# A change to a kernel

A Trainium2 kernel in Tile for eight cores. Each change is traced through the code before it is run; then its result is given, and at the end why.

## The kernel

This version passes the check below.

~~~python
import math
from contextlib import ExitStack
import concourse.bass as bass
import concourse.masks as masks
from concourse import mybir
from concourse.libnrt import PhysicalAddress, get_dma_mask_from_physical, logical_to_physical_core_id
AX = ("core_a", "core_b", "hbm")
BF = mybir.dt.bfloat16
F32 = mybir.dt.float32
I16 = mybir.dt.int16
A = mybir.AluOpType
ACTF = mybir.ActivationFunctionType
XAX = mybir.AxisListType.X
ET = mybir.EngineType
H = 512
KT = 4
F1 = 1248
F2 = 1376
CH = 344
S7 = math.sqrt(7.0)
EPS = 1e-5
GROUP = [list(range(8))]
def input_shard_spec():
    return {"L0_attn_hidden_states": (None, AX, None)}
def kernel(tc, ins, outs):
    nc = tc.nc
    out = outs[0]
    x_d = ins["L0_attn_hidden_states"]
    V, S, G, P = nc.vector, nc.scalar, nc.gpsimd, nc.tensor
    def after(later, earlier):
        tc.add_manual_dep(
            later.ins, earlier.ins.name,
            mybir.DependencyInfo(mybir.DependencyClass.Sync, mybir.DependencyReason.DATA),
            reason="order",
        )
    with ExitStack() as es:
        wp = es.enter_context(tc.sbuf_pool(name="wp", bufs=1))
        sp = es.enter_context(tc.sbuf_pool(name="sp", bufs=1))
        rot = es.enter_context(tc.sbuf_pool(name="rot", bufs=3))
        tip = es.enter_context(tc.sbuf_pool(name="tip", bufs=4))
        work = es.enter_context(tc.psum_pool(name="work", bufs=4))
        accp = es.enter_context(tc.psum_pool(name="accp", bufs=2))
        d2p = es.enter_context(tc.psum_pool(name="d2p", bufs=2))
        es.enter_context(tc.manual_schedule(engines={ET.PE, ET.Activation, ET.DVE, ET.SP, ET.Pool}))
        def wt(shape, dt, name):
            return wp.tile(shape, dt, name=name)
        def st(shape, name, dt=F32):
            return sp.tile(shape, dt, name=name)
        SH = F2 * H // 8
        SHF = SH // 128
        xb = wt([128, 2, H], BF, "xb")
        shard = wt([128, 3, SHF], BF, "shard")
        gnat = wt([128, H], BF, "gnat")
        unat = wt([128, H], BF, "unat")
        lnat = wt([128, 4, 128], BF, "lnat")
        fnat = wt([128, 4, 768], BF, "fnat")
        tb = st([128, 2], "tb")
        V.memset(tb[:], 0.0)
        S.activation(tb[:, 1:2], tb[:, 0:1], ACTF.Silu)
        first = nc.sync.dma_start(out=xb[:, 0, :], in_=x_d[0, :, :])
        nc.scalar.dma_start(out=xb[:, 1, :], in_=x_d[1, :, :])
        for arm in tc.SwitchCoreId([ET.Activation], n=128):
            r = int(arm.logical) % 8
            for i, k in enumerate(("L0_ffn_w_gate", "L0_ffn_w_up", "L0_ffn_w_down")):
                nc.scalar.dma_start(
                    out=shard[:, i, :],
                    in_=ins[k][:, :].flatten()[r * SH : (r + 1) * SH].rearrange("(p f) -> p f", p=128),
                )
        after(nc.sync.dma_start(out=gnat[:], in_=ins["L0_attn_gate_w"][:, :]), first)
        nc.sync.dma_start(out=unat[:], in_=ins["L0_attn_up_w"][:, :])
        f_src = ins["L0_attn_fuse_weight"].rearrange("(h p a) s g -> h p a (s g)", h=2, a=2)
        nc.sync.dma_start(out=fnat[:, 0:2, :], in_=f_src[0])
        wz = wt([128, 512], BF, "wz")
        V.memset(wz[:].bitcast(F32), 0.0)
        ones = st([128, 128], "ones")
        V.memset(ones[:], 1.0)
        ident = st([128, 128], "ident", BF)
        masks.make_identity(nc, ident[:])
        mhalf = st([128, 2], "mhalf")
        G.memset(mhalf[:], -0.5)
        ecst = st([128, 6], "ecst")
        G.memset(ecst[:], math.e)
        lp = st([128, 1], "lp", BF)
        disc = st([128, 6], "disc", BF)
        G.dma_start(out=disc[:], in_=ins["L0_attn_discount_factor"][:].partition_broadcast(128))
        G.dma_start(out=lp[:], in_=ins["L0_attn_local_point"].rearrange("(p o) -> p o", o=1))
        ones_b = st([128, 2], "ones_b", BF)
        V.memset(ones_b[:], 1.0)
        def ptile():
            return work.tile([128, KT, 128], BF, name="pt", tag="w")
        gtT = wt([128, KT, 128], BF, "gtT")
        upT = wt([128, KT, 128], BF, "upT")
        def gu_tr(src):
            pt = ptile()
            for k in range(KT):
                P.transpose(pt[:, k, :], src[:, 128 * k : 128 * k + 128], ident[:])
            return pt
        warm = work.tile([128, 512], F32, name="warm", tag="w")
        def warmup(n):
            for _ in range(n):
                P.matmul(warm[:], lhsT=wz[:, 0:128], rhs=wz[:], start=True, stop=True)
        warmup(8)
        P.matmul(warm[:, 0:160], lhsT=wz[:, 0:128], rhs=wz[:, 0:160], start=True, stop=True)
        allp = st([128, 8, 6], "allp")
        with tc.collective(replica_groups=GROUP, shared_outs=[allp[:]], sems=1) as cc:
            stt = st([128, 2, 6], "stt")
            mv = st([128, 2, 2], "mv")
            ve = st([128, 2], "ve")
            rstd = st([128, 2], "rstd")
            rm = st([128, 6], "rm")
            cm = st([128, 6], "cm")
            lpf = st([128, 1], "lpf")
            junk = wt([128, H], BF, "junk")
            part = st([128, 6], "part")
            G.memset(part[:], 0.0)
            junk2 = wt([128, SHF], BF, "junk2")
            absw = wt([128, 2, SHF], BF, "absw")
            pss = d2p.tile([128, 2], F32, name="pss", tag="d2")
            sa = st([128, 2], "sa")
            xn = wt([128, 2, H], BF, "xn")
            def abs_dev(t):
                S.activation(
                    junk[:], xb[:, t, :], ACTF.Abs, scale=-1.0, bias=mv[:, t, 0:1], accum_out=sa[:, t : t + 1]
                )
            def eps_pow(t):
                V.tensor_scalar(ve[:, t : t + 1], mv[:, t, 1:2], EPS, None, A.add)
                G.tensor_tensor(rstd[:, t : t + 1], ve[:, t : t + 1], mhalf[:, t : t + 1], A.pow)
            def abs_act(i, a, b, c):
                S.activation(junk2[:, a:b], shard[:, i, a:b], ACTF.Abs, accum_out=part[:, c : c + 1])
            def abs_pe(i, a, b, c):
                n = b - a
                op = V.tensor_scalar(
                    absw[:, c, 0:n].bitcast(I16), shard[:, i, a:b].bitcast(I16), 0x7FFF, None, A.bitwise_and
                )
                full = list(range(0, n - n % 128, 128))
                for k in full[:1] + [n - n % 128] * (n % 128 > 0) + full[1:]:
                    m = min(128, n - k)
                    P.matmul(
                        pss[0:m, c : c + 1], lhsT=absw[:, c, k : k + m], rhs=ones_b[:, 0:1],
                        start=k == 0, stop=k == full[-1],
                    )
                return op
            V.bn_stats(out=stt[:, 0, :], in_=xb[:, 0, :])
            V.bn_aggr(out=mv[:, 0, :], in_=stt[:, 0, :])
            abs_dev(0)
            V.bn_stats(out=stt[:, 1, :], in_=xb[:, 1, :])
            eps_pow(0)
            V.bn_aggr(out=mv[:, 1, :], in_=stt[:, 1, :])
            V.tensor_scalar(rm[:, 0:1], disc[:, 0:1], -1.0, None, A.mult)
            abs_act(0, 0, SHF, 0)
            abs_pe(1, 0, SHF, 0)
            eps_pow(1)
            abs_act(2, 0, SHF - 384, 4)
            V.tensor_tensor(rm[:, 1:6], disc[:, 0:5], disc[:, 1:6], A.subtract)
            V.tensor_copy(lpf[:], lp[:])
            mid = abs_pe(2, SHF - 384, SHF, 1)
            for t in range(2):
                V.tensor_scalar(
                    xn[:, t, :], xb[:, t, :], mv[:, t, 0:1], rstd[:, t : t + 1], A.subtract, A.mult
                )
            S.copy(part[:, 2:6:3], pss[:])
            after(nc.sync.dma_start(
                out=lnat[:], in_=ins["L0_attn_local_approx_output"].rearrange("(p a) s -> p a s", a=4)
            ), mid)
            nc.sync.dma_start(out=fnat[:, 2:4, :], in_=f_src[1])
            cc.remote_dma_broadcast_einops(allp[:], part[:], remote_sem=cc.sems[0], repeat="R p f -> S p R f")
            cc.wait_inc(cc.sems[0], 16, acquire=[allp[:]])
        G.tensor_tensor(cm[:], ecst[:], rm[:], A.pow)
        sc3 = st([128, 3], "sc3", BF)
        for i, k in enumerate(("L0_ffn_s_gate", "L0_ffn_s_up", "L0_ffn_s_down")):
            G.dma_start(out=sc3[:, i : i + 1], in_=ins[k][:].partition_broadcast(128))
        xnT = wt([128, KT, 256], BF, "xnT")
        fT = {(h, g): wt([128, 2, 256], BF, "fT%d%d" % (h, g)) for h in range(2) for g in (0, 2, 4)}
        laoT = wt([128, H], BF, "laoT")
        fv = fnat[:].rearrange("p a (s g) -> p a g s", g=6)
        pts = {}
        def lao_tr():
            pts["l"] = pt = ptile()
            for a in range(4):
                P.transpose(pt[:, a, :], lnat[:, a, :], ident[:])
        def lao_cp():
            S.copy(laoT[:].rearrange("s (p a) -> s a p", a=4), pts["l"][:])
        def fuse_tr(h, g):
            pts[h, g] = pt = ptile()
            for i in range(4):
                P.transpose(pt[:, i, :], fv[:, 2 * h + i % 2, g + i // 2, :], ident[:])
        def fuse_cp(h, g):
            S.copy(
                fT[h, g][:].rearrange("s g (p a) -> s g a p", a=2),
                pts[h, g][:].rearrange("s (g a) p -> s g a p", a=2),
            )
        def xn_tr(t):
            pt = ptile()
            for k in range(KT):
                P.transpose(pt[:, k, :], xn[:, t, 128 * k : 128 * k + 128], ident[:])
            V.tensor_copy(xnT[:, :, 128 * t : 128 * t + 128], pt[:])
        S.copy(gtT[:], gu_tr(gnat)[:])
        xn_tr(0)
        xn_tr(1)
        S.copy(upT[:], gu_tr(unat)[:])
        abs_dev(1)
        ga = d2p.tile([128, 256], F32, name="ga", tag="d2")
        ua = work.tile([128, 256], F32, name="ua", tag="w")
        for dst, w in ((ga, gtT), (ua, upT)):
            for t in range(2):
                for k in range(KT):
                    P.matmul(
                        dst[:, 128 * t : 128 * t + 128], lhsT=w[:, k, :], rhs=xnT[:, k, 128 * t : 128 * t + 128],
                        start=k == 0, stop=k == KT - 1,
                    )
        beta = st([128, 2], "beta")
        qsx = st([128, 2], "qsx")
        tot = st([128, 3], "tot")
        dl = wt([128, 256], F32, "dl")
        psw = work.tile([128, 48], F32, name="psw", tag="w")
        P.matmul(psw[:], lhsT=ones[:], rhs=allp[:].rearrange("p r c -> p (r c)"), start=True, stop=True)
        f1g = wt([128, KT, F1], BF, "f1g")
        f1u = wt([128, KT, F1], BF, "f1u")
        f1d = wt([128, 10, H], BF, "f1d")
        f2g = wt([128, KT, F2], BF, "f2g")
        f2u = wt([128, KT, F2], BF, "f2u")
        f2d = wt([128, 11, H], BF, "f2d")
        qb = wt([128, 2, 1408], BF, "qb")
        qT = wt([128, 2, 11, 128], BF, "qT")
        T = nc.sync.dma_start_transpose
        for a, b in ((0, 688), (688, 1376)):
            for w, k in ((f2g, "L0_ffn_w_gate"), (f2u, "L0_ffn_w_up")):
                T(out=w[:, :, a:b], in_=ins[k][a:b, :])
        T(out=f1g[:], in_=ins["L0_attn_ffn_gate_w"][:, :])
        T(out=f1u[:], in_=ins["L0_attn_ffn_up_w"][:, :])
        T(out=f1d[:, 0:5, :], in_=ins["L0_attn_ffn_down_w"][:, 0:640])
        beta = st([128, 2], "beta")
        qsx = st([128, 2], "qsx")
        tot = st([128, 3], "tot")
        dl = wt([128, 256], F32, "dl")
        dk = wt([128, 256], F32, "dk")
        tm = wt([128, 7, 256], BF, "tm")
        xqi = wt([128, 2, H], I16, "xqi")
        xq = wt([128, 2, H], BF, "xq")
        xqT = wt([128, KT, 256], BF, "xqT")
        wm = st([128, 3], "wm")
        rs = st([128, 3], "rs")
        gcuc = st([128, 2, 2], "gcuc")
        gc, uc = gcuc[:, 0, :], gcuc[:, 1, :]
        auc = st([128, 2], "auc")
        def power(m):
            V.scalar_tensor_tensor(
                tm[:, m + 1, :], tm[:, m, :], cm[:, m : m + 1], (dk if m == 4 else dl)[:], A.mult, A.mult
            )
        acc = [[p.tile([128, 256], F32, name="acc%d" % t, tag=tag) for p, tag in ((accp, "acc"), (d2p, "d2"))] for t in range(2)]
        def attn(g, h):
            w = laoT[:, 256 * h : 256 * h + 256] if g == 0 else fT[h, (g - 1) & ~1][:, (g - 1) & 1, :]
            for t in range(2):
                P.matmul(acc[t][h][:], lhsT=tm[:, g, 128 * t : 128 * t + 128], rhs=w, start=g == 1, stop=g == 6)
        keep = wt([128, 256], F32, "keep")
        V.tensor_scalar(dl[:], ga[:], lpf[:], None, A.subtract)
        V.scalar_tensor_tensor(beta[:], sa[:], 1.0 / H, rstd[:], A.mult, A.mult)
        V.tensor_scalar(qsx[:], beta[:], EPS, None, A.add)
        V.tensor_reduce(tot[:], psw[:].rearrange("p (r c q) -> p c r q", c=3, q=2), mybir.AxisListType.XY, A.add)
        S.copy(tm[:, 0, :], ua[:])
        power(0)
        V.tensor_scalar(wm[:], tot[:], 1.0 / (F2 * H), None, A.mult)
        V.reciprocal(qsx[:], qsx[:])
        fuse_tr(0, 0)
        fuse_cp(0, 0)
        fuse_tr(0, 2)
        fuse_cp(0, 2)
        S.activation(keep[:], dl[:], ACTF.Abs)
        power(1)
        V.tensor_scalar(rs[:], wm[:], EPS, None, A.add)
        V.scalar_tensor_tensor(qsx[:], qsx[:], S7, rstd[:], A.mult, A.mult)
        G.tensor_scalar(xqi[:, 0, :], xb[:, 0, :], mv[:, 0, 0:1], qsx[:, 0:1], A.subtract, A.mult)
        power(2)
        V.reciprocal(rs[:], rs[:])
        V.tensor_scalar(xqi[:, 1, :], xb[:, 1, :], mv[:, 1, 0:1], qsx[:, 1:2], A.subtract, A.mult)
        power(3)
        V.scalar_tensor_tensor(dk[:], keep[:], 2.5, dl[:], A.is_le, A.mult)
        V.tensor_scalar(xq[:, 1, :], xqi[:, 1, :], -8.0, 7.0, A.max, A.min)
        power(4)
        V.tensor_scalar(xq[:, 0, :], xqi[:, 0, :], -8.0, 7.0, A.max, A.min)
        fuse_tr(0, 4)
        lao_tr()
        fuse_tr(1, 0)
        fuse_cp(1, 0)
        fuse_cp(0, 4)
        attn(1, 0)
        fuse_tr(1, 2)
        fuse_cp(1, 2)
        lao_cp()
        attn(2, 0)
        attn(3, 0)
        attn(1, 1)
        attn(2, 1)
        attn(4, 0)
        G.tensor_tensor(wm[:], wm[:], sc3[:], A.mult)
        G.tensor_scalar(gc, beta[:], wm[:, 0:1], None, A.mult)
        G.tensor_scalar(uc, beta[:], wm[:, 1:2], None, A.mult)
        def ternA(w, i, act=False):
            n = w.shape[1] * w.shape[2]
            tmp = tip.tile([128, 1536], I16, name="ti")
            tv = tmp[:, 0:n].rearrange("p (a b) -> p a b", a=w.shape[1])
            if act:
                S.activation(tv, w, ACTF.Copy, scale=rs[:, i : i + 1])
            else:
                V.tensor_scalar(tv, w, rs[:, i : i + 1], None, A.mult)
            return tv
        def ternB(w, tv):
            V.tensor_scalar(w, tv, -1.0, 1.0, A.max, A.min)
        def tern2(w, i, c, act=(False, False)):
            ws = [w[:, :, CH * j : CH * j + CH] for j in (c, c + 1)]
            tv = [ternA(x, i, y) for x, y in zip(ws, act)]
            for x, y in zip(ws, tv):
                ternB(x, y)
        s2 = wt([128, 2, F2], F32, "s2")
        def f2mm(w, c, t):
            ps = work.tile([128, 512], F32, name="ps2", tag="w")
            for k in range(KT):
                P.matmul(
                    ps[:, 0:CH], lhsT=xqT[:, k, 128 * t : 128 * t + 128], rhs=w[:, k, CH * c : CH * c + CH],
                    start=k == 0, stop=k == KT - 1,
                )
            return ps
        def xq_tr(t):
            pt = ptile()
            for k in range(KT):
                P.transpose(pt[:, k, :], xq[:, t, 128 * k : 128 * k + 128], ident[:])
            S.copy(xqT[:, :, 128 * t : 128 * t + 128], pt[:])
        attn(3, 1)
        fuse_tr(1, 4)
        xq_tr(1)
        fuse_cp(1, 4)
        attn(4, 1)
        xq_tr(0)
        attn(5, 0)
        attn(0, 0)
        attn(0, 1)
        attn(5, 1)
        rr = {}
        def gate_relu(c):
            for t in range(2):
                ps = f2mm(f2g, c, t)
                rr[c, t] = rot.tile([128, CH], F32, name="r2", bufs=6)
                S.activation(rr[c, t][:], ps[:, 0:CH], ACTF.Relu, scale=gc[:, t : t + 1])
        def gate_sq(c, pool=False):
            for t in range(2):
                dst, r = s2[:, t, CH * c : CH * c + CH], rr[c, t]
                if pool:
                    G.tensor_tensor(dst, r[:], r[:], A.mult)
                else:
                    S.activation(dst, r[:], ACTF.Square)
        G.memset(qb[:, :, 640:672], 0.0)
        oscl = st([128, 2], "oscl")
        mx = st([128, 2, 3], "mx")
        gam = st([128, 2], "gam")
        qs = st([128, 2], "qs")
        def up(c):
            cs = slice(CH * c, CH * c + CH)
            for t in range(2):
                ps = f2mm(f2u, c, t)
                V.tensor_tensor(s2[:, t, cs], ps[:, 0:CH], s2[:, t, cs], A.mult)
        def absmax(c0, c1, i):
            V.tensor_reduce(
                mx[:, :, i], s2[:, :, CH * c0 : CH * c1], XAX, A.max, apply_absolute_value=True
            )
        g0, g1 = f2g[:, :, 0:CH], f2g[:, :, CH : 2 * CH]
        ti0 = ternA(g0, 0)
        ternB(g0, ti0)
        power(5)
        ti1 = ternA(g1, 0)
        ternB(g1, ti1)
        gate_relu(0)
        for h in range(2):
            attn(6, h)
        gate_sq(0, pool=True)
        tern2(f2u, 1, 0)
        gate_relu(1)
        gate_sq(1)
        tern2(f2g, 0, 2)
        up(0)
        up(1)
        tern2(f2u, 1, 2, act=(True, False))
        absmax(0, 2, 0)
        gate_relu(2)
        gate_relu(3)
        gate_sq(2)
        gate_sq(3, pool=True)
        V.scalar_tensor_tensor(auc[:], uc, -1.0, uc, A.mult, A.max)
        up(2)
        absmax(2, 3, 1)
        up(3)
        absmax(3, 4, 2)
        V.tensor_reduce(gam[:], mx[:], XAX, A.max)
        V.tensor_tensor(gam[:], gam[:], auc[:], A.mult)
        V.tensor_scalar(qs[:], gam[:], EPS, None, A.add)
        V.reciprocal(qs[:], qs[:])
        V.scalar_tensor_tensor(qs[:], qs[:], 127.0, uc, A.mult, A.mult)
        V.tensor_scalar(oscl[:], gam[:], wm[:, 2:3], 1.0 / 127.0, A.mult, A.mult)
        qi = [rot.tile([128, F2], I16, name="qi") for t in range(2)]
        def quantA(t, a, b):
            V.tensor_scalar(qi[t][:, a:b], s2[:, t, a:b], qs[:, t : t + 1], None, A.mult)
        def quantB(t):
            V.tensor_scalar(qb[:, t, 0:640], qi[t][:, 0:640], -128.0, 127.0, A.max, A.min)
            V.tensor_scalar(qb[:, t, 672:1408], qi[t][:, 640:F2], -128.0, 127.0, A.max, A.min)
        accs = [wt([128, H], F32, "accs%d" % t) for t in range(2)]
        h1 = wt([128, 10, 256], BF, "h1")
        def f2tern(a, b, act=False):
            return f2d[:, a:b, :], ternA(f2d[:, a:b, :], 2, act=act)
        def f1mm(w, i):
            ps = work.tile([128, 2, 256], F32, name="ps1", tag="w")
            for j in range(2):
                a = 128 * (2 * i + j)
                a = a if 2 * i + j < 5 else a - 32
                for k in range(KT):
                    P.matmul(ps[:, j, :], lhsT=w[:, k, a : a + 128], rhs=xnT[:, k, :], start=k == 0, stop=k == KT - 1)
            return ps
        sg = []
        for i in range(5):
            ps = f1mm(f1g, i)
            sg.append(rot.tile([128, 2, 256], F32, name="sg", bufs=5))
            S.activation(sg[i][:], ps[:], ACTF.Silu)
            if i == 1:
                S.activation(qi[1][:, 0:688], s2[:, 1, 0:688], ACTF.Copy, scale=qs[:, 1:2])
        quantA(0, 0, F2)
        quantB(0)
        quantA(1, 688, F2)
        quantB(1)
        T(out=f2d[:, 0:5, :], in_=ins["L0_ffn_w_down"][:, 0:640])
        T(out=qT[:, 0, :, :], in_=qb[:, 0, :])
        T(out=f2d[:, 5:11, :], in_=ins["L0_ffn_w_down"][:, 608:F2])
        T(out=f1d[:, 5:10, :], in_=ins["L0_attn_ffn_down_w"][:, 608:F1])
        T(out=qT[:, 1, :, :], in_=qb[:, 1, :])
        for i in range(5):
            ps = f1mm(f1u, i)
            V.tensor_tensor(h1[:, 2 * i : 2 * i + 2, :], ps[:], sg[i][:], A.mult)
            if i == 2:
                V.memset(h1[0:32, 5, :], 0.0)
                q0, q1 = f2tern(0, 2, True), f2tern(2, 5)
                ternB(*q1)
                ternB(*q0)
            if i < 2:
                for h in range(2):
                    S.copy(accs[i][:, 256 * h : 256 * h + 256], acc[i][h][:])
                G.tensor_tensor(accs[i][:], accs[i][:], xb[:, i, :], A.add)
        pieces = [(0, 0, 256), (0, 256, 512), (1, 0, 256), (1, 256, 512)]
        ev = []
        for i, (t, lo, hi) in enumerate(pieces):
            e = wt([128, 8, hi - lo], BF, "ev%d" % i)
            G.memset(e[:, 1:8, :].bitcast(F32), 0.0)
            ev.append(e)
        fin = []
        def f1down(i, j0, j1):
            t, lo, hi = pieces[i]
            if j0 == 0:
                fin.append(work.tile([128, hi - lo], F32, name="fin%d" % i, tag="w"))
            for j in range(j0, j1):
                P.matmul(
                    fin[i][:], lhsT=h1[:, j, 128 * t : 128 * t + 128], rhs=f1d[:, j, lo:hi],
                    start=j == 0, stop=j == 9,
                )
        def ffn2down(dst, t, lo, hi, j0=0, j1=11):
            for j in range(j0, j1):
                P.matmul(dst, lhsT=qT[:, t, j, :], rhs=f2d[:, j, lo:hi], start=j == 0, stop=j == 10)
        with tc.collective(replica_groups=GROUP, shared_outs=[e[:, 1:8, :] for e in ev], sems=len(pieces)) as cc:
            def send(i, own):
                e, sem = ev[i], cc.sems[i]
                t, lo, hi = pieces[i]
                for arm in tc.SwitchCoreId([ET.Pool, ET.SP], n=128):
                    lg = int(arm.logical)
                    r = lg % 8
                    mine = arm.pa.phys
                    def phys(rank):
                        return logical_to_physical_core_id(lg - r + rank, arm.node_id_4, trn_type="TRN2")
                    if r != 0:
                        pa = PhysicalAddress.from_phys(phys(0), node_id=arm.node_id_4)
                        cc.remote_dma(
                            e[:, r, :], e[:, 0, :], remote_sem=sem, pid=pa.pnc, routing_id=pa.rid,
                            dma_engine_mask=get_dma_mask_from_physical(mine, phys(0)),
                        )
                    else:
                        for k in own:
                            ot, a, b = pieces[k]
                            nc.sync.dma_start(out=out[ot, 0:128, a:b], in_=ev[k][:, 0, :])
                        if i == 0:
                            cc.wait_entry_barrier(synchronizes=[x[:, 1:8, :] for x in ev])
                        n = sum(bin(get_dma_mask_from_physical(phys(k), mine)).count("1") for k in range(1, 8))
                        cc.wait_inc(sem, n, acquire=[e[:, 1:8, :]])
                        nc.sync.dma_start(
                            out=out[t, 128:1024, lo:hi].rearrange("(r p) f -> p r f", p=128), in_=e[:, 1:8, :]
                        )
            def combine(src, t, lo, hi):
                V.scalar_tensor_tensor(
                    accs[t][:, lo:hi], src, oscl[:, t : t + 1], accs[t][:, lo:hi], A.mult, A.add
                )
            def add(dst, i):
                t, lo, hi = pieces[i]
                V.tensor_tensor(dst, fin[i][:], accs[t][:, lo:hi], A.add)
            for i in range(4):
                f1down(i, 0, 5)
            dh = [d2p.tile([128, 256], F32, name="dh%d" % i, tag="d2") for i in range(2)]
            for i in range(2):
                ffn2down(dh[i][:], *pieces[i], 0, 5)
            q1 = f2tern(7, 9, True)
            ternB(*f2tern(5, 7))
            q2 = f2tern(9, 11)
            ternB(*q1)
            ternB(*q2)
            for j in (5, 7, 9):
                for i in range(2):
                    ffn2down(dh[i][:], *pieces[i], j, j + 2)
            for i in range(2):
                combine(dh[i][:], *pieces[i])
            for i in range(2):
                f1down(i, 5, 10)
                add(ev[i][:, 0, :], i)
            send(0, (0, 1))
            for i in range(2, 4):
                t, lo, hi = pieces[i]
                f1down(i, 5, 10)
                add(accs[t][:, lo:hi], i)
            dh.append(accp.tile([128, 256], F32, name="dh2", tag="acc"))
            dh += [p.tile([128, 128], F32, name="dh3", tag=tag) for p, tag in ((d2p, "d2"), (accp, "acc"))]
            for d, i, a, b in ((dh[2], 2, 0, 256), (dh[3], 3, 0, 128), (dh[4], 3, 128, 256)):
                t, base, _ = pieces[i]
                cs = slice(base + a, base + b)
                ffn2down(d[:], t, cs.start, cs.stop)
                V.scalar_tensor_tensor(
                    ev[i][:, 0, a:b], d[:], oscl[:, t : t + 1], accs[t][:, cs], A.mult, A.add
                )
                if a == 0 and b < 256:
                    continue
                send(i - 1, (i,))
            send(3, ())
~~~

## The check

Each version is built for the chip and then run in the instruction-level simulator with its race detector on. The run must end, and the outputs must be finite and agree with the reference within bounds. A version can fail by a data race, a semaphore race, a deadlock, NaN or inf, wrong values, a read of memory that it has not written, or a refusal by the build. The simulator fills memory that was never written with NaN and refuses most reads of bytes that still belong to an earlier tile. Tile gives a tile its slot at its first write; tiles of one tag take their slots in the order in which the code first writes them, while other ready work may be reordered; a deadlock over slots is found when the kernel is built.

## Change 1, to the kernel above

~~~diff
--- before.py
+++ after.py
@@ -70,6 +70,9 @@
         nc.sync.dma_start(out=unat[:], in_=ins["L0_attn_up_w"][:, :])
         f_src = ins["L0_attn_fuse_weight"].rearrange("(h p a) s g -> h p a (s g)", h=2, a=2)
         nc.sync.dma_start(out=fnat[:, 0:2, :], in_=f_src[0])
+        sc3 = st([128, 3], "sc3", BF)
+        for i, k in enumerate(("L0_ffn_s_gate", "L0_ffn_s_up", "L0_ffn_s_down")):
+            nc.sync.dma_start(out=sc3[:, i : i + 1], in_=ins[k][:].partition_broadcast(128))
         wz = wt([128, 512], BF, "wz")
         V.memset(wz[:].bitcast(F32), 0.0)
         ones = st([128, 128], "ones")
@@ -166,9 +169,6 @@
             cc.remote_dma_broadcast_einops(allp[:], part[:], remote_sem=cc.sems[0], repeat="R p f -> S p R f")
             cc.wait_inc(cc.sems[0], 16, acquire=[allp[:]])
         G.tensor_tensor(cm[:], ecst[:], rm[:], A.pow)
-        sc3 = st([128, 3], "sc3", BF)
-        for i, k in enumerate(("L0_ffn_s_gate", "L0_ffn_s_up", "L0_ffn_s_down")):
-            G.dma_start(out=sc3[:, i : i + 1], in_=ins[k][:].partition_broadcast(128))
         xnT = wt([128, KT, 256], BF, "xnT")
         fT = {(h, g): wt([128, 2, 256], BF, "fT%d%d" % (h, g)) for h in range(2) for g in (0, 2, 4)}
         laoT = wt([128, H], BF, "laoT")
@@ -179,7 +179,7 @@
             for a in range(4):
                 P.transpose(pt[:, a, :], lnat[:, a, :], ident[:])
         def lao_cp():
-            S.copy(laoT[:].rearrange("s (p a) -> s a p", a=4), pts["l"][:])
+            V.tensor_copy(laoT[:].rearrange("s (p a) -> s a p", a=4), pts["l"][:])
         def fuse_tr(h, g):
             pts[h, g] = pt = ptile()
             for i in range(4):
@@ -202,6 +202,8 @@
         ga = d2p.tile([128, 256], F32, name="ga", tag="d2")
         ua = work.tile([128, 256], F32, name="ua", tag="w")
         for dst, w in ((ga, gtT), (ua, upT)):
+            if dst is ua:
+                fuse_tr(0, 0)
             for t in range(2):
                 for k in range(KT):
                     P.matmul(
@@ -244,40 +246,42 @@
         gc, uc = gcuc[:, 0, :], gcuc[:, 1, :]
         auc = st([128, 2], "auc")
         def power(m):
-            V.scalar_tensor_tensor(
-                tm[:, m + 1, :], tm[:, m, :], cm[:, m : m + 1], (dk if m == 4 else dl)[:], A.mult, A.mult
-            )
+            V.scalar_tensor_tensor(tm[:, m + 1, :], tm[:, m, :], cm[:, m : m + 1], dl[:], A.mult, A.mult)
+        dkc = wt([128, 256], F32, "dkc")
+        dlc = wt([128, 256], F32, "dlc")
         acc = [[p.tile([128, 256], F32, name="acc%d" % t, tag=tag) for p, tag in ((accp, "acc"), (d2p, "d2"))] for t in range(2)]
         def attn(g, h):
             w = laoT[:, 256 * h : 256 * h + 256] if g == 0 else fT[h, (g - 1) & ~1][:, (g - 1) & 1, :]
             for t in range(2):
                 P.matmul(acc[t][h][:], lhsT=tm[:, g, 128 * t : 128 * t + 128], rhs=w, start=g == 1, stop=g == 6)
         keep = wt([128, 256], F32, "keep")
+        nb = st([128, 2], "nb")
         V.tensor_scalar(dl[:], ga[:], lpf[:], None, A.subtract)
+        G.tensor_scalar(dlc[:], dl[:], cm[:, 5:6], 1.0, A.mult, A.mult)
         V.scalar_tensor_tensor(beta[:], sa[:], 1.0 / H, rstd[:], A.mult, A.mult)
         V.tensor_scalar(qsx[:], beta[:], EPS, None, A.add)
         V.tensor_reduce(tot[:], psw[:].rearrange("p (r c q) -> p c r q", c=3, q=2), mybir.AxisListType.XY, A.add)
+        V.reciprocal(qsx[:], qsx[:])
+        V.tensor_scalar(wm[:], tot[:], 1.0 / (F2 * H), None, A.mult)
+        V.scalar_tensor_tensor(qsx[:], qsx[:], S7, rstd[:], A.mult, A.mult)
         S.copy(tm[:, 0, :], ua[:])
         power(0)
-        V.tensor_scalar(wm[:], tot[:], 1.0 / (F2 * H), None, A.mult)
-        V.reciprocal(qsx[:], qsx[:])
-        fuse_tr(0, 0)
+        V.scalar_tensor_tensor(nb[:], mv[:, :, 0], -1.0, qsx[:], A.mult, A.mult)
+        V.tensor_scalar(rs[:], wm[:], EPS, None, A.add)
+        power(1)
+        V.reciprocal(rs[:], rs[:])
+        power(2)
+        power(3)
+        V.scalar_tensor_tensor(dk[:], keep[:], 2.5, dl[:], A.is_le, A.mult)
+        for t in range(2):
+            G.tensor_scalar(xqi[:, t, :], xb[:, t, :], qsx[:, t : t + 1], nb[:, t : t + 1], A.mult, A.add)
+        G.tensor_scalar(dkc[:], dk[:], cm[:, 4:5], 1.0, A.mult, A.mult)
+        G.tensor_tensor(tm[:, 5, :], tm[:, 4, :], dkc[:], A.mult)
+        G.tensor_tensor(tm[:, 6, :], tm[:, 5, :], dlc[:], A.mult)
         fuse_cp(0, 0)
         fuse_tr(0, 2)
         fuse_cp(0, 2)
         S.activation(keep[:], dl[:], ACTF.Abs)
-        power(1)
-        V.tensor_scalar(rs[:], wm[:], EPS, None, A.add)
-        V.scalar_tensor_tensor(qsx[:], qsx[:], S7, rstd[:], A.mult, A.mult)
-        G.tensor_scalar(xqi[:, 0, :], xb[:, 0, :], mv[:, 0, 0:1], qsx[:, 0:1], A.subtract, A.mult)
-        power(2)
-        V.reciprocal(rs[:], rs[:])
-        V.tensor_scalar(xqi[:, 1, :], xb[:, 1, :], mv[:, 1, 0:1], qsx[:, 1:2], A.subtract, A.mult)
-        power(3)
-        V.scalar_tensor_tensor(dk[:], keep[:], 2.5, dl[:], A.is_le, A.mult)
-        V.tensor_scalar(xq[:, 1, :], xqi[:, 1, :], -8.0, 7.0, A.max, A.min)
-        power(4)
-        V.tensor_scalar(xq[:, 0, :], xqi[:, 0, :], -8.0, 7.0, A.max, A.min)
         fuse_tr(0, 4)
         lao_tr()
         fuse_tr(1, 0)
@@ -286,12 +290,13 @@
         attn(1, 0)
         fuse_tr(1, 2)
         fuse_cp(1, 2)
-        lao_cp()
         attn(2, 0)
         attn(3, 0)
+        lao_cp()
+        for t in range(2):
+            V.tensor_scalar(xq[:, t, :], xqi[:, t, :], -8.0, 7.0, A.max, A.min)
         attn(1, 1)
         attn(2, 1)
-        attn(4, 0)
         G.tensor_tensor(wm[:], wm[:], sc3[:], A.mult)
         G.tensor_scalar(gc, beta[:], wm[:, 0:1], None, A.mult)
         G.tensor_scalar(uc, beta[:], wm[:, 1:2], None, A.mult)
@@ -327,10 +332,11 @@
             S.copy(xqT[:, :, 128 * t : 128 * t + 128], pt[:])
         attn(3, 1)
         fuse_tr(1, 4)
+        fuse_cp(1, 4)
+        xq_tr(0)
+        attn(4, 0)
+        attn(4, 1)
         xq_tr(1)
-        fuse_cp(1, 4)
-        attn(4, 1)
-        xq_tr(0)
         attn(5, 0)
         attn(0, 0)
         attn(0, 1)
@@ -365,7 +371,6 @@
         g0, g1 = f2g[:, :, 0:CH], f2g[:, :, CH : 2 * CH]
         ti0 = ternA(g0, 0)
         ternB(g0, ti0)
-        power(5)
         ti1 = ternA(g1, 0)
         ternB(g1, ti1)
         gate_relu(0)
~~~

### Trace

1. Hunks in order.
 - `sc3` moves up: three one-column DMAs go from the GpSimd queue to the SP queue, behind the `fnat[:, 0:2, :]` load.
 - The old `G.dma_start` block for `sc3` is removed.
 - `lao_cp` moves from `S.copy` to `V.tensor_copy` (PSUM to SBUF, `laoT`).
 - `fuse_tr(0, 0)` is issued on TensorE between the `ga` and `ua` matmuls (PSUM tag "w").
 - `power` always uses `dl`; new tiles are `dkc`, `dlc` [128,256] F32 and `nb` [128,2].
 - The attention block is reordered: `dlc`, the second `xqi` half, `dkc`, `tm[:, 5]` and `tm[:, 6]` go to GpSimd. The line that writes `dk` now stands above the `fuse_cp(0, 0)` ... `S.activation(keep...)` lines.
 - `lao_cp` and the `xq` clamps move after `attn(3, 0)`; `attn(4, 0)` moves after `xq_tr(0)`; `xq_tr` order becomes 0 then 1; `power(5)` is removed.

2. `sc3`. Each DMA writes `sc3[:, i : i + 1]`, bf16, broadcast from one element, with no cast and no transpose, so SP may issue it. Its only reader is `G.tensor_tensor(wm[:], wm[:], sc3[:], A.mult)`, far below. Can that read outrun the DMAs? They are traced earlier and touch the same tile, so Tile generates the wait. The removed block held no manual dependency. Closed.

3. `lao_cp` on VectorE. It has one PSUM input in bf16 and writes bf16 to SBUF, which VectorE may do. Closed.

4. PSUM tag "w", four slots. First writes from the changed place on run: `pt` of `fuse_tr(0, 0)`, `ua`, `psw`, `pt` of (0,2), then (0,4), lao, (1,0), (1,2).
 - The slot of (0,0) is freed by `fuse_cp(0, 0)` on ScalarE.
 - The slot of `ua` is freed by `S.copy(tm[:, 0, :], ua[:])`.
 - The slot of `psw` is freed by the `tot` reduction, which stands early on VectorE.
 - (1,2) takes the slot of (0,2), freed by `fuse_cp(0, 2)`.
 - For (1,4) and `xq_tr(0)`, the slot of (1,0) is freed by `fuse_cp(1, 0)`, that of (0,4) by `fuse_cp(0, 4)`, and that of lao by the VectorE copy ahead of the `xq` clamps.
 None of these frees waits on a later TensorE instruction by itself. The tag gives no cycle, provided that VectorE reaches those lines.

5. `power`, `dlc`, `dkc`. Are the products the same?
 - Old `power(4)`: `tm[4] * cm[4] * dk` into `tm[5]`. New: `dkc = dk * cm[:, 4:5] * 1.0`, then `tm[5] = tm[4] * dkc`. Same up to rounding.
 - Old `power(5)`: `tm[5] * cm[5] * dl`. New: `dlc = dl * cm[:, 5:6]`, then `tm[6] = tm[5] * dlc`. Same.
 All operands are in SBUF, so GpSimd may read them. `cm` is written by `G.tensor_tensor(cm[:], ecst[:], rm[:], A.pow)` above, and `dl` by the VectorE line just above the `dlc` line. Closed as to algebra.

6. `xqi`. Old: `(xb - mean) * qsx`. New: `xb * qsx + nb` with `nb = -mean * qsx`. `nb` is written after the last `qsx` update (`S7, rstd`), which follows the reciprocal. The value agrees apart from ties in rounding. Both halves are then clamped into `xq`, before `xq_tr(0)` and `xq_tr(1)`. Closed.

7. `attn` order. `start=g == 1` is first met at `attn(1, h)` and `stop=g == 6` at `attn(6, h)`. `attn(4, 0)` comes after 1, 2 and 3 for h = 0 and before 6. `tm[:, 4, :]` comes from `power(3)` and `fT[0, 2]` from `fuse_cp(0, 2)`. For h = 1, g = 4 also needs only `fT[1, 2]`, written by `fuse_cp(1, 2)`. Sound.

8. `dk`. The changed code reads, in this order:
 `power(3)`
 `V.scalar_tensor_tensor(dk[:], keep[:], 2.5, dl[:], A.is_le, A.mult)`
 then the GpSimd lines, `fuse_cp(0, 0)`, `fuse_tr(0, 2)`, `fuse_cp(0, 2)`, and only then
 `S.activation(keep[:], dl[:], ACTF.Abs)`.
 Who writes `keep` before the VectorE read? `keep = wt([128, 256], F32, "keep")` only names the tile. A look through the rest of the kernel finds no other write of `keep`. In the passing code the activation stood before `power(1)`, so ahead of the `dk` line; its line in the file is context here, and the `dk` line was moved above it.

9. Can scheduling rescue this? Dependencies are tracked in trace order. The `dk` read has no earlier writer, so no read-after-write edge to ScalarE is made. Instead the later activation becomes a write after that read, so it has to wait for the `dk` instruction. Also, VectorE and ScalarE are both among the `manual_schedule` engines. No schedule consistent with those edges puts |dl| in `keep` before `dk` reads it.

10. What the read meets. `keep` has not had its first write, so it has no slot, or a slot whose bytes are never-written NaN. If the instruction did run on NaN, `is_le` against 2.5 might give 0, `dk` would be zero or NaN, and `tm[5]` and `tm[6]` would be spoiled; but the unwritten read comes before any such value. Another possible form is that the builder finds a tile whose read precedes its slot, and stops in a scheduling cycle. The printed lines do not show which message appears; the underlying fault is the same read before the write.

11. Remaining places. `if dst is ua` is a plain Python identity test and runs `fuse_tr(0, 0)` once; `pts[0, 0]` is consumed by `fuse_cp(0, 0)`. Two `G.tensor_scalar` calls with an immediate second scalar 1.0 look ordinary. The growth in SBUF is about 2 KiB per partition for `dkc` and `dlc`.

12. Weighing. Steps 2 to 7 close. Step 8 is certain on every schedule: `dk` reads `keep` before the only line that writes it. The forecast is a failure as a read of memory never written, with a build-time slot deadlock as the second possibility and spoiled values third.

Verdict before the run: it reads memory that it has not written, or goes out of bounds (chance of passing: 3 in 100).

### Result

The version read memory that it had not written, or went out of bounds.

~~~text
concourse.bass_interp.WorkerFailure: Worker process crashed during simulation: 2 (exit code 1), 3 (exit code 1), 4 (exit code 1), 5 (exit code 1), 6 (exit code 1), 7 (exit code 1), 8 (exit code 1)
Worker 2 raised RuntimeError: Attempt to read data for sbuf tensor keep_699 (id: 69) accessed memory that's uninitialized
(The other workers' errors are in this exception's `raised`, and on stderr.)
~~~

## Trying a fix

Step 8 found this fault. Worker 2's `keep_699` (id: 69) is its `keep` tile; 699 and 69 label that tensor. A repair must write |dl| before the `dk` line; directly above it keeps ScalarE's existing order after `S.copy(tm[:, 0, :], ua[:])`. No other printed place shows this slip.

~~~diff
--- before.py
+++ after.py
@@ -273,4 +273,5 @@
         power(2)
         power(3)
+        S.activation(keep[:], dl[:], ACTF.Abs)
         V.scalar_tensor_tensor(dk[:], keep[:], 2.5, dl[:], A.is_le, A.mult)
         for t in range(2):
@@ -282,5 +283,4 @@
         fuse_tr(0, 2)
         fuse_cp(0, 2)
-        S.activation(keep[:], dl[:], ACTF.Abs)
         fuse_tr(0, 4)
         lao_tr()
~~~

The activation now writes `keep` from the finished `dl`, and Tile makes the `dk` read wait for it. ScalarE needs no later TensorE or VectorE work there, so no cycle arises. No tile or byte is added. The remaining risk is a second fault hidden behind the first, such as the changed rounding of `xqi` or the GpSimd products; both look small. Chance of passing: 88 in 100.

The patched version passed the check.

The run confirms that writing `keep` ahead of the `dk` line suffices; the patched version was not run on a chip. It cures the fault and keeps the whole change. "keeps ScalarE's existing order" is false: the activation stood behind `fuse_cp(0, 0)` and `fuse_cp(0, 2)`, and these copies now queue behind it and its wait for `dl`. Any place between the `dl` write and the `dk` line would order the read.

## Why change 1 failed

The rule that decides the case is that the bytes a VectorE instruction reads must be written in trace order before it reads them. It comes from the code and the message.

In the kernel first shown, the activation stood before `power(1)` and the `dk` line after `power(3)`; that order gave the wait on ScalarE.

A chip would be harmed too (not run): `dk` would be gated by leftover bytes in `keep`, and `tm[:, 5, :]` and `tm[:, 6, :]` are built from it.

The trace in hindsight. The forecast was right, and step 8 decided it. The message settles step 10's doubt: the build ended and the simulator refused the read, so no slot deadlock arose. Step 2's "with no cast" rested on the dtype of the `s_` inputs, which is not printed; the patched version keeps those SP loads, so the build accepts them. Step 9's edges are inferred from how dependencies are tracked, and agree with the message. Step 11 called the immediate 1.0 ordinary without a rule; the patched version keeps those lines too, and its pass also bears out the changed rounding that step 6 allowed.

To carry over. When a line is moved, or a writer is left below a line that moved up, find for each operand the lines that write the bytes it reads, on whatever engine, and check that the write it needs still comes earlier in trace order.
